# A change to a kernel

A Trainium2 kernel in Tile. Each change is traced through the code before it is run; then its result is given, and at the end why.

## The inputs

The reference program's inputs, by name, type and shape:

~~~text
x: float32 [64, 256, 256]
ctx_768: float32 [64, 77, 192]
L0_xattn_Wq: float32 [256, 512]
L0_xattn_Wk: float32 [192, 512]
L0_xattn_Wv: float32 [192, 512]
L0_xattn_Wo: float32 [512, 256]
L0_xattn_bo: float32 [256]
L0_ffn_sim_matrix: float32 [256, 16]
L0_ffn_gates: float32 [16]
L0_ffn_q_proj: float32 [16, 256, 64]
L0_ffn_k_proj: float32 [16, 256, 64]
L0_ffn_v_proj: float32 [16, 256, 64]
L0_ffn_o_proj: float32 [16, 64, 256]
~~~

## The kernel

This version passes the check below.

~~~python
from contextlib import ExitStack
import concourse.bass as bass
import concourse.tile as tile
from concourse import mybir
from concourse._compat import with_exitstack
from concourse.masks import make_identity
F32 = mybir.dt.float32
AF = mybir.ActivationFunctionType
ALU = mybir.AluOpType
AX = mybir.AxisListType
PSUM = bass.MemoryType.PSUM
P = 128
NB = 64
T = 256
NT = T // P
D = 256
NC = 77
DC = 192
CH = 96
H = 8
HP = H // 2
DH = 64
INNER = H * DH
E = 16
W3 = 3 * DH
GB = 4
SCALE = DH ** -0.5
EPS = 1e-5
TINY = 1e-12
MASKED = -1e30
PAD = -1e30
TAKEN = -2e30
@with_exitstack
def tile_xattn_ffn(
    ctx: ExitStack,
    tc: tile.TileContext,
    x: bass.AP,
    ctxT: bass.AP,
    wq: bass.AP,
    wk: bass.AP,
    wv: bass.AP,
    wo: bass.AP,
    bo: bass.AP,
    sim: bass.AP,
    gates: bass.AP,
    wqkv: bass.AP,
    wout: bass.AP,
    out: bass.AP,
):
    nc = tc.nc
    nb = x.shape[0]
    cpool = ctx.enter_context(tc.tile_pool(name="cpool", bufs=1))
    io = ctx.enter_context(tc.tile_pool(name="io", bufs=3))
    wk_p = ctx.enter_context(tc.tile_pool(name="wk", bufs=2))
    st_p = ctx.enter_context(tc.tile_pool(name="st", bufs=4))
    ps_p = ctx.enter_context(tc.tile_pool(name="ps", bufs=5, space=PSUM))
    pq_p = ctx.enter_context(tc.tile_pool(name="pq", bufs=3, space=PSUM))
    def bank(name):
        return ps_p.tile([P, 512], F32, tag="ps", name=name)
    xs = {}
    cts = {}
    def load_x(b):
        xs[b] = io.tile([P, NT, D], F32, tag="x", name=f"x_{b}", bufs=4)
        nc.sync.dma_start(xs[b], x[b].rearrange("(t p) d -> p t d", p=P))
    def load_ctx(g):
        n = min(GB, nb - g * GB) * NC
        cts[g] = io.tile([CH, 2, GB * NC], F32, tag="ct", name=f"ct_{g}", bufs=2)
        nc.sync.dma_start(
            cts[g][:, :, :n],
            ctxT[:, g * GB * NC : g * GB * NC + n].rearrange("(cc p) n -> p cc n", p=CH),
        )
    load_x(0)
    load_ctx(0)
    wk_sb = cpool.tile([CH, 2, INNER], F32, name="wk_sb")
    nc.sync.dma_start(wk_sb, wk.rearrange("(cc p) f -> p cc f", p=CH))
    wq_sb = cpool.tile([P, 2, INNER], F32, name="wq_sb")
    nc.sync.dma_start(wq_sb, wq.rearrange("(cc p) f -> p cc f", p=P))
    wv_sb = cpool.tile([CH, 2, INNER], F32, name="wv_sb")
    nc.sync.dma_start(wv_sb, wv.rearrange("(cc p) f -> p cc f", p=CH))
    bo_sb = cpool.tile([P, D], F32, name="bo_sb")
    nc.sync.dma_start(bo_sb, bo.rearrange("(o f) -> o f", o=1).broadcast_to([P, D]))
    gates_sb = cpool.tile([P, E], F32, name="gates_sb")
    nc.sync.dma_start(gates_sb, gates.rearrange("(o f) -> o f", o=1).broadcast_to([P, E]))
    sim_sb = cpool.tile([P, 2, E], F32, name="sim_sb")
    nc.sync.dma_start(sim_sb, sim.rearrange("(cc p) e -> p cc e", p=P))
    wo_sb = cpool.tile([P, HP, D], F32, name="wo_sb")
    nc.sync.dma_start(wo_sb, wo.rearrange("(j p) f -> p j f", p=P))
    wqkv_sb = cpool.tile([P, 2, E, W3], F32, name="wqkv_sb")
    nc.sync.dma_start(
        wqkv_sb.rearrange("p cc e d -> p cc (e d)"), wqkv.rearrange("(cc p) f -> p cc f", p=P)
    )
    wout_sb = cpool.tile([P, E // 2, D], F32, name="wout_sb")
    nc.sync.dma_start(wout_sb, wout.rearrange("(j p) f -> p j f", p=P))
    ident = cpool.tile([P, P], F32, name="ident")
    make_identity(nc, ident)
    mask = cpool.tile([P, 3, P], F32, name="mask")
    nc.gpsimd.memset(mask, 0.0)
    for blk in (0, 2):
        nc.gpsimd.affine_select(
            out=mask[:, blk, :],
            in_=mask[:, blk, :],
            compare_op=ALU.is_ge,
            fill=MASKED,
            base=0,
            pattern=[[-1, P]],
            channel_multiplier=1,
        )
    ones = cpool.tile([P, P], F32, name="ones")
    nc.gpsimd.memset(ones, 1.0)
    expo = cpool.tile([P, 2, NT], F32, name="expo")
    nc.gpsimd.memset(expo[:, 0, :], -0.5)
    nc.gpsimd.memset(expo[:, 1, :], 0.5)
    half = cpool.tile([P, E], F32, name="half")
    nc.gpsimd.memset(half, 0.5)
    lpad = []
    picks = []
    for k in range(2):
        lp = cpool.tile([P, NT, E + 8], F32, name=f"lpad_{k}")
        nc.gpsimd.memset(lp, PAD)
        lpad.append(lp)
        pk = cpool.tile([P, NT, 8], F32, name=f"picks_{k}")
        nc.gpsimd.memset(pk, PAD)
        picks.append(pk)
    sig = cpool.tile([P, E], F32, name="sig")
    nc.scalar.activation(sig, gates_sb, AF.Tanh, scale=0.5)
    nc.vector.tensor_scalar(sig, sig, 0.5, 0.5, op0=ALU.mult, op1=ALU.add)
    simn = cpool.tile([P, 2, E], F32, name="simn")
    def prepare_sim():
        sq = wk_p.tile([P, 2, E], F32, tag="simsq", name="simsq", bufs=1)
        nc.vector.tensor_tensor(sq, sim_sb, sim_sb, ALU.mult)
        ps = bank("ps_sim")
        for cc in range(2):
            nc.tensor.matmul(ps[:, :E], ones, sq[:, cc, :], start=cc == 0, stop=cc == 1)
        nrm = wk_p.tile([P, E], F32, tag="simn", name="simnrm", bufs=1)
        nc.vector.tensor_copy(nrm, ps[:, :E])
        root = wk_p.tile([P, E], F32, tag="simr", name="simroot", bufs=1)
        nc.gpsimd.tensor_tensor(root, nrm, half, ALU.pow)
        inv = wk_p.tile([P, E], F32, tag="simi", name="siminv", bufs=1)
        nc.vector.tensor_scalar(inv, root, TINY, None, op0=ALU.max)
        nc.vector.reciprocal(inv, inv)
        for cc in range(2):
            nc.vector.tensor_tensor(simn[:, cc, :], sim_sb[:, cc, :], inv, ALU.mult)
    def layernorm(src, tag, b, with_norm):
        stats = st_p.tile([P, NT, 6], F32, tag=f"bs{tag}", name=f"bs{tag}_{b}")
        mv = st_p.tile([P, NT, 2], F32, tag=f"mv{tag}", name=f"mv{tag}_{b}")
        for t in range(NT):
            nc.vector.bn_stats(stats[:, t, :], src[:, t, :])
            nc.vector.bn_aggr(mv[:, t, :], stats[:, t, :])
        base = st_p.tile([P, 2, NT], F32, tag=f"ba{tag}", name=f"ba{tag}_{b}")
        root = st_p.tile([P, 2, NT], F32, tag=f"ro{tag}", name=f"ro{tag}_{b}")
        k = 2 if with_norm else 1
        nc.vector.tensor_scalar(base[:, 0, :], mv[:, :, 1], EPS, None, op0=ALU.add)
        if with_norm:
            nc.vector.tensor_scalar(
                base[:, 1, :], mv[:, :, 1], float(D), 0.0, op0=ALU.mult, op1=ALU.max
            )
        nc.gpsimd.tensor_tensor(root[:, :k, :], base[:, :k, :], expo[:, :k, :], ALU.pow)
        y = wk_p.tile([P, NT, D], F32, tag=f"ln{tag}", name=f"ln{tag}_{b}")
        for t in range(NT):
            nc.vector.tensor_scalar(
                y[:, t, :],
                src[:, t, :],
                mv[:, t, 0:1],
                root[:, 0, t : t + 1],
                op0=ALU.subtract,
                op1=ALU.mult,
            )
        rn = None
        if with_norm:
            rn = st_p.tile([P, NT], F32, tag=f"rn{tag}", name=f"rn{tag}_{b}")
            nc.vector.tensor_tensor(rn, root[:, 0, :], root[:, 1, :], ALU.mult)
            nc.vector.tensor_scalar(rn, rn, TINY, None, op0=ALU.max)
            nc.vector.reciprocal(rn, rn)
        return y, rn
    def transposed(y, tag, b):
        ps = bank(f"pt{tag}_{b}")
        psv = ps.rearrange("p (c n) -> p c n", c=2)
        for c in range(2):
            for t in range(NT):
                nc.tensor.transpose(
                    psv[:, c, t * P : (t + 1) * P], y[:, t, c * P : (c + 1) * P], ident
                )
        yT = wk_p.tile([P, 2, T], F32, tag=f"T{tag}", name=f"T{tag}_{b}")
        nc.scalar.copy(yT.rearrange("p c n -> p (c n)"), ps)
        return yT
    kts = {}
    def project_k(g):
        n = min(GB, nb - g * GB) * NC
        kt = wk_p.tile([P, HP, GB * NC], F32, tag="kT", name=f"kT_{g}")
        for j in range(HP):
            ps = bank(f"pk_{g}_{j}")
            for cc in range(2):
                nc.tensor.matmul(
                    ps[:, :n],
                    wk_sb[:, cc, j * P : (j + 1) * P],
                    cts[g][:, cc, :n],
                    start=cc == 0,
                    stop=cc == 1,
                )
            nc.scalar.copy(kt[:, j, :n], ps[:, :n])
        kts[g] = kt
    x1s = {}
    def cross_attention(b):
        g, bl = divmod(b, GB)
        if bl == 0:
            project_k(g)
            yield
        if bl == 1 and (g + 1) * GB < nb:
            load_ctx(g + 1)
        if b + 2 < nb:
            load_x(b + 2)
        xt = xs.pop(b)
        kt, ct = kts[g], cts[g]
        y, _ = layernorm(xt, "a", b, False)
        xb = wk_p.tile([P, NT, D], F32, tag="xb", name=f"xb_{b}")
        for t in range(NT):
            nc.gpsimd.tensor_tensor(xb[:, t, :], xt[:, t, :], bo_sb, ALU.add)
        yT = transposed(y, "a", b)
        yield
        v = wk_p.tile([NC, INNER], F32, tag="v", name=f"v_{b}")
        ps = bank(f"pv_{b}")
        for cc in range(2):
            nc.tensor.matmul(
                ps[:NC, :],
                ct[:, cc, bl * NC : (bl + 1) * NC],
                wv_sb[:, cc, :],
                start=cc == 0,
                stop=cc == 1,
            )
        nc.scalar.copy(v, ps[:NC, :])
        yield
        qT = wk_p.tile([P, HP, T], F32, tag="qT", name=f"qT_{b}")
        for jj in range(2):
            ps = bank(f"pqT_{b}_{jj}")
            psv = ps.rearrange("p (j n) -> p j n", j=2)
            for j in range(2):
                h0 = (2 * jj + j) * P
                for cc in range(2):
                    nc.tensor.matmul(
                        psv[:, j, :],
                        wq_sb[:, cc, h0 : h0 + P],
                        yT[:, cc, :],
                        start=cc == 0,
                        stop=cc == 1,
                    )
            nc.scalar.copy(qT[:, 2 * jj : 2 * jj + 2, :].rearrange("p j n -> p (j n)"), ps)
            yield
        prT = wk_p.tile([NC, 2, HP, T], F32, tag="prT", name=f"prT_{b}")
        for t in range(NT):
            banks = [bank(f"psc_{b}_{t}_{r}") for r in range(2)]
            for j in range(HP):
                for r in range(2):
                    rows = slice(r * DH, (r + 1) * DH)
                    nc.tensor.matmul(
                        banks[r][:, j * NC : (j + 1) * NC],
                        qT[rows, j, t * P : (t + 1) * P],
                        kt[rows, j, bl * NC : (bl + 1) * NC],
                        start=True,
                        stop=True,
                    )
            mx = st_p.tile([P, 2, HP], F32, tag="mx", name=f"mx_{b}_{t}")
            pr = wk_p.tile([P, 2, HP, NC], F32, tag="pr", name=f"pr_{b}_{t}")
            for r in range(2):
                sc = banks[r][:, : HP * NC].rearrange("p (j n) -> p j n", j=HP)
                nc.vector.reduce_max(mx[:, r, :], sc, axis=AX.X)
                nc.vector.tensor_tensor(
                    pr[:, r, :, :],
                    sc,
                    mx[:, r, :].unsqueeze(2).broadcast_to([P, HP, NC]),
                    ALU.subtract,
                )
            prf = pr.rearrange("p r j n -> p (r j) n")
            nc.scalar.activation(prf, prf, AF.Exp, scale=SCALE)
            sm = st_p.tile([P, H], F32, tag="sm", name=f"sm_{b}_{t}")
            nc.vector.reduce_sum(sm, prf, axis=AX.X)
            nc.vector.reciprocal(sm, sm)
            nc.gpsimd.tensor_tensor(
                prf, prf, sm.unsqueeze(2).broadcast_to([P, H, NC]), ALU.mult
            )
            yield
            for r in range(2):
                ps = bank(f"ppT_{b}_{t}_{r}")
                for j in range(HP):
                    nc.tensor.transpose(ps[:NC, j * P : (j + 1) * P], pr[:, r, j, :], ident)
                nc.scalar.copy(
                    prT[:, r, :, t * P : (t + 1) * P],
                    ps[:NC, :].rearrange("p (j n) -> p j n", j=HP),
                )
            yield
        oT = wk_p.tile([P, HP, T], F32, tag="oT", name=f"oT_{b}")
        for jj in range(2):
            ps = bank(f"pav_{b}_{jj}")
            psv = ps.rearrange("p (j n) -> p j n", j=2)
            for j in range(2):
                for r in range(2):
                    h0 = (2 * (2 * jj + j) + r) * DH
                    nc.tensor.matmul(
                        psv[r * DH : (r + 1) * DH, j, :],
                        v[:, h0 : h0 + DH],
                        prT[:, r, 2 * jj + j, :],
                        start=True,
                        stop=True,
                    )
            nc.scalar.copy(oT[:, 2 * jj : 2 * jj + 2, :].rearrange("p j n -> p (j n)"), ps)
            yield
        ps = bank(f"pwo_{b}")
        psv = ps.rearrange("p (t n) -> p t n", t=NT)
        for t in range(NT):
            for j in range(HP):
                nc.tensor.matmul(
                    psv[:, t, :],
                    oT[:, j, t * P : (t + 1) * P],
                    wo_sb[:, j, :],
                    start=j == 0,
                    stop=j == HP - 1,
                )
        x1 = wk_p.tile([P, NT, D], F32, tag="x1", name=f"x1_{b}", bufs=3)
        nc.vector.tensor_tensor(x1, psv, xb, ALU.add)
        x1s[b] = x1
        yield
    def gating(b, hT, rn):
        lp, pk = lpad[b % 2], picks[b % 2]
        ps = bank(f"plg_{b}")
        psv = ps[:, : NT * E].rearrange("p (t e) -> p t e", t=NT)
        for t in range(NT):
            for cc in range(2):
                nc.tensor.matmul(
                    psv[:, t, :],
                    hT[:, cc, t * P : (t + 1) * P],
                    simn[:, cc, :],
                    start=cc == 0,
                    stop=cc == 1,
                )
        lg = lp[:, :, :E]
        top = st_p.tile([P, NT, 8], F32, tag="top", name=f"top_{b}")
        left = st_p.tile([P, NT, E + 8], F32, tag="left", name=f"left_{b}")
        for t in range(NT):
            nc.vector.scalar_tensor_tensor(
                lp[:, t, :E], psv[:, t, :], rn[:, t : t + 1], sig, op0=ALU.mult, op1=ALU.subtract
            )
            nc.vector.max(top[:, t, :], lp[:, t, :E])
        nc.vector.tensor_copy(pk[:, :, 0:2], top[:, :, 0:2])
        for t in range(NT):
            nc.vector.match_replace(left[:, t, :], pk[:, t, :], lp[:, t, :], TAKEN)
        idle = st_p.tile([P, NT, 1], F32, tag="idle", name=f"idle_{b}")
        nc.vector.tensor_scalar(idle, top[:, :, 0:1], 0.0, None, op0=ALU.is_le)
        gmax = st_p.tile([P, NT, 1], F32, tag="gmax", name=f"gmax_{b}")
        nc.vector.tensor_scalar(gmax, top[:, :, 0:1], 0.0, None, op0=ALU.max)
        full = [P, NT, E]
        msk = st_p.tile(full, F32, tag="msk", name=f"msk_{b}")
        nc.vector.scalar_tensor_tensor(
            msk, left[:, :, :E], 1.5 * PAD, idle.broadcast_to(full), op0=ALU.is_le, op1=ALU.mult
        )
        nc.vector.scalar_tensor_tensor(msk, lg, 0.0, msk, op0=ALU.is_gt, op1=ALU.add)
        rw = st_p.tile(full, F32, tag="rw", name=f"rw_{b}")
        nc.vector.scalar_tensor_tensor(
            rw, lg, 0.0, gmax.broadcast_to(full), op0=ALU.max, op1=ALU.subtract
        )
        nc.scalar.activation(rw, rw, AF.Exp)
        nc.vector.tensor_tensor(rw, rw, msk, ALU.mult)
        tot = st_p.tile([P, NT], F32, tag="tot", name=f"tot_{b}")
        nc.vector.reduce_sum(tot, rw, axis=AX.X)
        nc.vector.reciprocal(tot, tot)
        nc.vector.tensor_tensor(rw, rw, tot.unsqueeze(2).broadcast_to(full), ALU.mult)
        return rw
    def expert_attention(b):
        x1 = x1s.pop(b)
        h, rn = layernorm(x1, "f", b, True)
        hT = transposed(h, "f", b)
        rw = gating(b, hT, rn)
        yield
        acc = wk_p.tile([P, NT, W3], F32, tag="acc", name=f"acc_{b}")
        for t in range(NT):
            for g in range(E // 2):
                ps = pq_p.tile([P, 2, W3], F32, tag="pq", name=f"pq_{b}_{t}_{g}")
                for cc in range(2):
                    nc.tensor.matmul(
                        ps,
                        hT[:, cc, t * P : (t + 1) * P],
                        wqkv_sb[:, cc, 2 * g : 2 * g + 2, :],
                        start=cc == 0,
                        stop=cc == 1,
                    )
                for k in range(2):
                    e = 2 * g + k
                    if e == 0:
                        nc.vector.tensor_scalar(
                            acc[:, t, :], ps[:, k, :], rw[:, t, e : e + 1], None, op0=ALU.mult
                        )
                    else:
                        nc.vector.scalar_tensor_tensor(
                            acc[:, t, :],
                            ps[:, k, :],
                            rw[:, t, e : e + 1],
                            acc[:, t, :],
                            op0=ALU.mult,
                            op1=ALU.add,
                        )
                yield
        ps = bank(f"pqk_{b}")
        for t in range(NT):
            nc.tensor.transpose(ps[:, t * P : (t + 1) * P], acc[:, t, 0 : 2 * DH], ident)
        qT = wk_p.tile([DH, T], F32, tag="fqT", name=f"fqT_{b}")
        kT = wk_p.tile([DH, T], F32, tag="fkT", name=f"fkT_{b}")
        nc.scalar.copy(qT, ps[:DH, :T])
        nc.scalar.copy(kT, ps[DH:, :T])
        yield
        ps = bank(f"psf_{b}")
        nc.tensor.matmul(ps[:, :P], qT[:, :P], kT[:, :P], start=True, stop=True)
        nc.tensor.matmul(ps[:, P : 3 * P], qT[:, P:], kT, start=True, stop=True)
        pf = wk_p.tile([P, 3, P], F32, tag="pf", name=f"pf_{b}")
        nc.vector.tensor_tensor(
            pf, ps[:, : 3 * P].rearrange("p (k n) -> p k n", k=3), mask, ALU.add
        )
        mx = st_p.tile([P, NT], F32, tag="fmx", name=f"fmx_{b}")
        sm = st_p.tile([P, NT], F32, tag="fsm", name=f"fsm_{b}")
        blocks = (pf[:, 0, :], pf[:, 1:3, :].rearrange("p k n -> p (k n)"))
        for t in range(NT):
            nc.vector.reduce_max(mx[:, t : t + 1], blocks[t], axis=AX.X)
        nc.vector.tensor_scalar(mx, mx, -SCALE, None, op0=ALU.mult)
        for t in range(NT):
            nc.scalar.activation(
                blocks[t],
                blocks[t],
                AF.Exp,
                bias=mx[:, t : t + 1],
                scale=SCALE,
                accum_out=sm[:, t : t + 1],
            )
        nc.vector.reciprocal(sm, sm)
        rwn = st_p.tile([P, NT, E], F32, tag="rwn", name=f"rwn_{b}")
        nc.vector.tensor_tensor(
            rwn, rw, sm.unsqueeze(2).broadcast_to([P, NT, E]), ALU.mult
        )
        yield
        ps = bank(f"pfT_{b}")
        for k in range(3):
            nc.tensor.transpose(ps[:, k * P : (k + 1) * P], pf[:, k, :], ident)
        pfT = wk_p.tile([P, 3, P], F32, tag="pfT", name=f"pfT_{b}")
        nc.scalar.copy(pfT.rearrange("p k n -> p (k n)"), ps[:, : 3 * P])
        yield
        ps = bank(f"pfa_{b}")
        nc.tensor.matmul(ps[:, :DH], pfT[:, 0, :], acc[:, 0, 2 * DH :], start=True, stop=True)
        nc.tensor.matmul(
            ps[:, DH : 2 * DH], pfT[:, 1, :], acc[:, 0, 2 * DH :], start=True, stop=False
        )
        nc.tensor.matmul(
            ps[:, DH : 2 * DH], pfT[:, 2, :], acc[:, 1, 2 * DH :], start=False, stop=True
        )
        at = wk_p.tile([P, NT, DH], F32, tag="at", name=f"at_{b}")
        nc.vector.tensor_copy(at.rearrange("p t d -> p (t d)"), ps[:, : NT * DH])
        mixed = wk_p.tile([P, NT, E, DH], F32, tag="mixed", name=f"mixed_{b}")
        for t in range(NT):
            nc.gpsimd.tensor_tensor(
                mixed[:, t, :, :],
                at[:, t : t + 1, :].broadcast_to([P, E, DH]),
                rwn[:, t, :].unsqueeze(2).broadcast_to([P, E, DH]),
                ALU.mult,
            )
        yield
        mixT = wk_p.tile([P, NT, E // 2, P], F32, tag="mixT", name=f"mixT_{b}")
        for t in range(NT):
            for jj in range(2):
                ps = bank(f"pmT_{b}_{t}_{jj}")
                for j in range(4):
                    e = 2 * (4 * jj + j)
                    nc.tensor.transpose(
                        ps[:, j * P : (j + 1) * P],
                        mixed[:, t, e : e + 2, :].rearrange("p e d -> p (e d)"),
                        ident,
                    )
                nc.scalar.copy(
                    mixT[:, t, 4 * jj : 4 * jj + 4, :].rearrange("p j n -> p (j n)"), ps
                )
                yield
        ps = bank(f"po_{b}")
        psv = ps.rearrange("p (t n) -> p t n", t=NT)
        for t in range(NT):
            for j in range(E // 2):
                nc.tensor.matmul(
                    psv[:, t, :],
                    mixT[:, t, j, :],
                    wout_sb[:, j, :],
                    start=j == 0,
                    stop=j == E // 2 - 1,
                )
        res = io.tile([P, NT, D], F32, tag="res", name=f"res_{b}")
        nc.vector.tensor_tensor(res, psv, x1, ALU.add)
        nc.sync.dma_start(out[b].rearrange("(t p) d -> p t d", p=P), res)
        yield
    if nb > 1:
        load_x(1)
    for b in range(nb + 1):
        a = cross_attention(b) if b < nb else iter(())
        f = expert_attention(b - 1) if b > 0 else iter(())
        more = True
        while more:
            more = False
            for gen, steps in ((f, 2), (a, 1)):
                for _ in range(steps):
                    if next(gen, a) is None:
                        more = True
        if b == 0:
            prepare_sim()
def kernel(**inputs):
    import numpy as np
    import concourse.bacc as bacc
    from concourse.bass_utils import run_bass_kernel_spmd
    a = {k: np.asarray(v) for k, v in inputs.items()}
    qkv = np.concatenate(
        [a["L0_ffn_q_proj"], a["L0_ffn_k_proj"], a["L0_ffn_v_proj"]], axis=2
    )
    arrays = {
        "x": a["x"],
        "ctxT": a["ctx_768"].reshape(-1, DC).T,
        "wq": a["L0_xattn_Wq"],
        "wk": a["L0_xattn_Wk"],
        "wv": a["L0_xattn_Wv"],
        "wo": a["L0_xattn_Wo"],
        "bo": a["L0_xattn_bo"],
        "sim": a["L0_ffn_sim_matrix"],
        "gates": a["L0_ffn_gates"],
        "wqkv": qkv.transpose(1, 0, 2).reshape(D, E * W3),
        "wout": a["L0_ffn_o_proj"].reshape(E * DH, D),
    }
    arrays = {k: np.ascontiguousarray(v) for k, v in arrays.items()}
    nc = bacc.Bacc("TRN2", target_bir_lowering=False, num_devices=1)
    args = [
        nc.dram_tensor(k, v.shape, mybir.dt.from_np(v.dtype), kind="ExternalInput").ap()
        for k, v in arrays.items()
    ]
    shape = a["x"].shape
    args.append(nc.dram_tensor("out", shape, F32, kind="ExternalOutput").ap())
    with tile.TileContext(nc) as tc:
        tile_xattn_ffn(tc, *args)
    r = run_bass_kernel_spmd(nc, [arrays], core_ids=[0])
    return r.results[0]["out"]
~~~

## The check

Each version is built for the chip and then run in the instruction-level simulator with its race detector on. The run must end, and the outputs must be finite and agree with the reference within bounds. A version can fail by a data race, a semaphore race, a deadlock, NaN or inf, wrong values, a read of memory that it has not written, or a refusal by the build. The simulator fills memory that was never written with NaN and refuses most reads of bytes that still belong to an earlier tile. Tile gives a tile its slot at its first write; tiles of one tag take their slots in the order in which the code first writes them, while other ready work may be reordered; a deadlock over slots is found when the kernel is built.

## Change 1, to the kernel above

~~~diff
--- before.py
+++ after.py
@@ -199,7 +199,8 @@
                 )
             nc.scalar.copy(kt[:, j, :n], ps[:, :n])
         kts[g] = kt
-    x1s = {}
+    routed = {}
+    combined = {}
     def cross_attention(b):
         g, bl = divmod(b, GB)
         if bl == 0:
@@ -245,7 +246,7 @@
                     )
             nc.scalar.copy(qT[:, 2 * jj : 2 * jj + 2, :].rearrange("p j n -> p (j n)"), ps)
             yield
-        prT = wk_p.tile([NC, 2, HP, T], F32, tag="prT", name=f"prT_{b}")
+        prs = []
         for t in range(NT):
             banks = [bank(f"psc_{b}_{t}_{r}") for r in range(2)]
             for j in range(HP):
@@ -277,11 +278,14 @@
             nc.gpsimd.tensor_tensor(
                 prf, prf, sm.unsqueeze(2).broadcast_to([P, H, NC]), ALU.mult
             )
+            prs.append(pr)
             yield
+        prT = wk_p.tile([NC, 2, HP, T], F32, tag="prT", name=f"prT_{b}")
+        for t in range(NT):
             for r in range(2):
                 ps = bank(f"ppT_{b}_{t}_{r}")
                 for j in range(HP):
-                    nc.tensor.transpose(ps[:NC, j * P : (j + 1) * P], pr[:, r, j, :], ident)
+                    nc.tensor.transpose(ps[:NC, j * P : (j + 1) * P], prs[t][:, r, j, :], ident)
                 nc.scalar.copy(
                     prT[:, r, :, t * P : (t + 1) * P],
                     ps[:NC, :].rearrange("p (j n) -> p j n", j=HP),
@@ -314,9 +318,14 @@
                     start=j == 0,
                     stop=j == HP - 1,
                 )
-        x1 = wk_p.tile([P, NT, D], F32, tag="x1", name=f"x1_{b}", bufs=3)
+        x1 = wk_p.tile([P, NT, D], F32, tag="x1", name=f"x1_{b}", bufs=4)
         nc.vector.tensor_tensor(x1, psv, xb, ALU.add)
-        x1s[b] = x1
+        yield
+        h, rn = layernorm(x1, "f", b, True)
+        yield
+        hT = transposed(h, "f", b)
+        yield
+        routed[b] = (x1, hT, gating(b, hT, rn))
         yield
     def gating(b, hT, rn):
         lp, pk = lpad[b % 2], picks[b % 2]
@@ -363,13 +372,9 @@
         nc.vector.reciprocal(tot, tot)
         nc.vector.tensor_tensor(rw, rw, tot.unsqueeze(2).broadcast_to(full), ALU.mult)
         return rw
-    def expert_attention(b):
-        x1 = x1s.pop(b)
-        h, rn = layernorm(x1, "f", b, True)
-        hT = transposed(h, "f", b)
-        rw = gating(b, hT, rn)
-        yield
-        acc = wk_p.tile([P, NT, W3], F32, tag="acc", name=f"acc_{b}")
+    def expert_projections(b):
+        x1, hT, rw = routed.pop(b)
+        acc = wk_p.tile([P, NT, W3], F32, tag="acc", name=f"acc_{b}", bufs=3)
         for t in range(NT):
             for g in range(E // 2):
                 ps = pq_p.tile([P, 2, W3], F32, tag="pq", name=f"pq_{b}_{t}_{g}")
@@ -397,6 +402,9 @@
                             op1=ALU.add,
                         )
                 yield
+        combined[b] = (x1, rw, acc)
+    def expert_attention(b):
+        x1, rw, acc = combined.pop(b)
         ps = bank(f"pqk_{b}")
         for t in range(NT):
             nc.tensor.transpose(ps[:, t * P : (t + 1) * P], acc[:, t, 0 : 2 * DH], ident)
@@ -490,17 +498,20 @@
         yield
     if nb > 1:
         load_x(1)
-    for b in range(nb + 1):
-        a = cross_attention(b) if b < nb else iter(())
-        f = expert_attention(b - 1) if b > 0 else iter(())
-        more = True
-        while more:
-            more = False
-            for gen, steps in ((f, 2), (a, 1)):
-                for _ in range(steps):
-                    if next(gen, a) is None:
-                        more = True
-        if b == 0:
+    stages = ((cross_attention, 18), (expert_projections, 16), (expert_attention, 10))
+    for i in range(nb + len(stages) - 1):
+        order = []
+        running = []
+        for n, (stage, steps) in enumerate(stages):
+            if 0 <= i - n < nb:
+                running.append(stage(i - n))
+                order += [((k + 0.5) / steps, running[-1]) for k in range(steps)]
+        for _, run in sorted(order, key=lambda o: o[0]):
+            next(run, None)
+        for run in running:
+            for _ in run:
+                pass
+        if i == 0:
             prepare_sim()
 def kernel(**inputs):
     import numpy as np
~~~

### Trace

1. The hunks, in order.
- `x1s` is replaced by `routed` and `combined`, both Python dicts.
- `prs = []` collects the `pr` tiles (tag `pr`, 2 slots). The `prT` allocation moves below the score loop, and the transposes move into a second `t` loop that reads `prs[t]`.
- `x1` goes from 3 to 4 slots. `layernorm(x1, "f", ...)`, `transposed(h, "f", b)` and `gating(b, hT, rn)` now run at the end of `cross_attention(b)`.
- `expert_projections(b)` is split off, and `acc` gets 3 slots.
- `expert_attention(b)` starts from `combined.pop(b)`.
- The driver interleaves three stages with lags 0, 1 and 2. `prepare_sim()` is still called after the body of trip `i == 0`.

2. `pr` slots. Can both tiles be live? For one `b`, `pr_b_0` and `pr_b_1` are written, then both are transposed. Tag `pr` has the pool default of 2. `pr_{b+1}_0` is first written in the next trip, after the code has traced all transposes of `prs[0]`. Two live tiles fit two slots. The score banks are read by `reduce_max` and the subtraction before any `ppT` bank is needed, so at most a few of the five `ps` slots are held.

3. `prT`. It is first written by `nc.scalar.copy(prT[:, r, :, t * P : (t + 1) * P], ...)`. Four copies (t = 0,1 and r = 0,1) cover all of `[NC, 2, HP, T]`, and the `pav` matmuls come after them. Coverage is complete.

4. Lifetimes across trips.
- `x1_b` is written in trip b and last read by `res` in trip b+2. When `x1_{b+2}` is written, tiles b, b+1 and b+2 are live: three, with 4 slots.
- `rw_b` (tag `rw`, 4 slots) is read by `rwn` in trip b+2, before `gating(b+2)` writes `rw_{b+2}`: two live.
- `acc_b` is written in trip b+1 and last read by the `pfa` matmuls in trip b+2, so two are live, with 3 slots.
- `Tf` has 2 slots. `hT_b` is written in trip b and read through trip b+1; `hT_{b+1}` takes the second slot at the end of trip b+1; `hT_{b+2}` reuses the first, whose readers all precede it.
- `lpad[b % 2]` and `picks[b % 2]` are touched only inside `gating(b)`, so no later stage holds `lg`.

5. Dict hand-off. Trip 1 starts `cross_attention(1)` and `expert_projections(0)`. The latter's first `next` pops `routed[0]`. Trip 0 drained `cross_attention(0)` with `for _ in run: pass`, so `routed[0]` exists. Trip 2 pops `combined[0]`, set in the drain of trip 1 because that assignment follows the sixteenth yield. The last trip is i = nb+1, where `0 <= i - n < nb` admits only n = 2. No KeyError arises.

6. Space. Bytes per partition:
- `cpool`: the weights give 4·4096 + 24576 + 8192 = 49152; the rest is 4560; sum 53712.
- `io`: 8192 + 4928 + 6144 = 19264.
- `wk`: about 129280, with `x1` at 8192, `acc` at 4608 and `mixed` and `mixT` at 16384 each.
- `st`: about 3776.

The total is 206032, and rounding small tiles up to 32 bytes adds about 1.1 KB. The Trainium skill's SBUF page gives about 208 KiB usable, which is 212992. It fits, with roughly 5.8 KB left.

7. The moved `gating`. Which operands does it read, and who writes them before `gating(0)`? The list is `lpad`, `picks`, `sig`, `hT`, `rn` and `simn`.
- `lpad` and `picks` are memset in the preamble.
- `sig` is written by the Tanh activation and the `tensor_scalar` in the preamble.
- `hT` and `rn` are made just before, in the same generator.
- `simn` is allocated by `simn = cpool.tile([P, 2, E], F32, name="simn")`. Its only writer is `nc.vector.tensor_tensor(simn[:, cc, :], sim_sb[:, cc, :], inv, ALU.mult)`, inside `prepare_sim`.

8. When does `prepare_sim` run against `gating(0)`? At i = 0 only n = 0 passes the range test, so `running = [cross_attention(0)]` and `order` has 18 entries. Yields of `cross_attention(0)`, where `bl == 0`:
- `project_k` 1, after `yT` 1, after `v` 1, `qT` 2: five so far.
- Scores for two t: 2. Transposes for two t: 2. `oT` 2: eleven.
- After `x1` 1, after the layernorm 1, after `transposed` 1, after `routed[b]` 1: fifteen.

Eighteen `next(run, None)` calls pass all fifteen, so `gating(0)` is traced inside the sorted loop. The drain would have reached it in any case. Only then comes `if i == 0: prepare_sim()`.

9. In the old driver, `gating(0)` belonged to `expert_attention(0)`, traced in trip b = 1, after the `prepare_sim()` of trip 0. The changed code reverses that order. The matmul `nc.tensor.matmul(psv[:, t, :], hT[...], simn[:, cc, :], ...)` for b = 0 is traced with four reads of `simn` (t = 0,1 and cc = 0,1) and no earlier write.

10. Could Tile repair this by reordering? Dependencies follow the traced access history: a read before a write makes the later write wait for the read (write after read), never the reverse. The scheduler may move ready work but not that pair. `prepare_sim`'s writes to `simn` therefore land after the matmuls of `gating(0)`, on every schedule. No memset or DMA touches `simn` either, since the DMA fills `sim_sb`, a different tile.

11. What would be seen? `simn` has no write, hence no slot, when it is first read. The access is to memory that nothing has filled, and the simulator's fill there is NaN. The report should be the read itself rather than a downstream NaN in `plg_0`, `lp` and `rw`, since the matmul operand comes first. A slot complaint at build is another shape of the same fault. For b >= 1, `gating` comes after `prepare_sim` and is sound.

12. Remaining places. `expert_projections` reads `rw[:, t, e : e + 1]` from SBUF and `ps` from PSUM on VectorE: one PSUM tensor input, unchanged. GpSimd's operands in the moved layernorm are `base`, `expo` and `root`, all in SBUF. In the `ps` tag, the `plg` and `ptf` banks each have a prompt reader, and no generator holds a bank over a yield. No deadlock is seen.

13. Weighing. The slot counts, the space and the hand-off hold. One fault is certain on every schedule: `gating(0)` reads `simn` before `prepare_sim` writes it. The forecast is a failure as a read of never-written memory. NaN or a build-time complaint about the unallocated tile are the less likely labels.

Verdict before the run: it reads memory that it has not written, or goes out of bounds (chance of passing: 3 in 100).

### Result

The version read memory that it had not written, or went out of bounds.

~~~text
RuntimeError: Attempt to read data for sbuf tensor simn_126 (id: 27) accessed memory that's uninitialized
~~~

## Trying a fix

Steps 7 to 11 found this fault: `simn_126` in the message is `simn`, read by the `gating(0)` matmul before `prepare_sim` writes it. A repair must trace `prepare_sim()` ahead of trip 0; before the driver loop, no step count matters.

~~~diff
--- before.py
+++ after.py
@@ -499,4 +499,5 @@
     if nb > 1:
         load_x(1)
+    prepare_sim()
     stages = ((cross_attention, 18), (expert_projections, 16), (expert_attention, 10))
     for i in range(nb + len(stages) - 1):
@@ -512,6 +513,4 @@
             for _ in run:
                 pass
-        if i == 0:
-            prepare_sim()
 def kernel(**inputs):
     import numpy as np
~~~

Both halves of `simn` are now written before any `gating` is traced, so each matmul waits for them. `prepare_sim` takes one `ps` bank and releases it after `tensor_copy`; its inputs `sim_sb`, `ones` and `half` are filled in the preamble. No tile or slot is added, so the space total stays. The remaining risk is a second fault in the three-stage interleave that the early stop hid, but the slot counts there hold. Chance of passing: 93 in 100.

The patched version passed the check.

The run confirms that the patched version passes the check; it was not run on a chip. The patch cures the fault and keeps the three stages. It gives up only the late place of `prepare_sim()`, whose work is now traced ahead of batch 0. "A repair must trace `prepare_sim()` ahead of trip 0" is too strict: a call inside trip 0, traced before `gating(0)`, would also write `simn` first.

## Why change 1 failed

Tile orders accesses as the code traces them: a read traced before the first write has nothing to wait for. The rule comes from the stated tracking of dependencies. In the first kernel the equally late `if b == 0: prepare_sim()` was safe, because `gating(0)` belonged to `expert_attention(0)`, begun in trip `b` = 1.

A chip would be harmed too (not run): TensorE would multiply leftover SBUF bytes, so the gating logits of batch 0 would be wrong.

The trace in hindsight. The forecast was right, and by the real cause. Steps 7 to 10 decided it, and they hold, as do the 206032 bytes, the fifteen yields and the four reads. The result closes step 11's doubt: the build did not refuse the tile, and the check stopped at a read of it rather than at a later NaN. Step 12's finding of no deadlock agrees with the pass of the patched version, which keeps the same stages and pools. No step rested on left-out lines.

To carry over. When a consumer moves to an earlier stage of a generator-driven pipeline, list every shared constant that it reads and check that the call that writes each one is traced before the first trip reaches the consumer.
